# A change to a kernel

A Trainium2 kernel in raw Bass. Each change is traced through the code before it is run; then its result is given, and at the end why.

## The inputs

From the reference program:

~~~python
kernel_name = 'mk_recurrent_d1_jaxref_r8_281d79'
~~~

The reference program's inputs, by name, type and shape:

~~~text
L0_attn_x: float32 [16, 256, 128]
L0_attn_Wq: float32 [128, 128]
L0_attn_Aq: float32 [128, 8]
L0_attn_Bq: float32 [8, 128]
L0_attn_Wk: float32 [128, 128]
L0_attn_Ak: float32 [128, 8]
L0_attn_Bk: float32 [8, 128]
L0_attn_Wv: float32 [128, 128]
L0_attn_Av: float32 [128, 8]
L0_attn_Bv: float32 [8, 128]
L0_attn_Wp: float32 [128, 128]
L0_ffn_W1: float32 [8, 128, 512]
L0_ffn_b1: float32 [8, 512]
L0_ffn_W2: float32 [8, 512, 128]
L0_ffn_b2: float32 [8, 128]
L0_ffn_Wr: float32 [128, 8]
L0_ffn_br: float32 [8]
~~~

## The kernel

This version passes the check below. Parts that the changes do not touch are left out, as marked.

~~~python
from contextlib import ExitStack
import numpy as np
import concourse.bass as bass
import concourse.mybir as mybir
F32 = mybir.dt.float32
BF16 = mybir.dt.bfloat16
I32 = mybir.dt.int32
U32 = mybir.dt.uint32
ALU = mybir.AluOpType
ACT = mybir.ActivationFunctionType
AX = mybir.AxisListType
P = 128
NB, T, D = 16, 256, 128
NT = NB * T // P
H, DH = 16, 8
NP = H // 2
BLK = 64
NBLK = T // BLK
RANK = 8
LORA_SCALE = 16 / RANK
E, HID = 8, 512
VL = BLK + E
NC_H = HID // P
WE = HID + NC_H * D + NC_H
WB = WE + 2 * NC_H
SLOT_TILES = (NB * T + E * (P - 1)) // P
EPS = 1e-5
LN_GROUPS = (slice(0, NT // 4), slice(NT // 4, NT // 2), slice(NT // 2, NT))
NEG = -1e30
PLACES_Q = (slice(0, 3), slice(3, 6, 2), slice(4, 5))
PLACES_K = (slice(2, 5), slice(0, 6, 5), slice(1, 2))
TERMS = 6
CONST_ROW = 48
MAX_ROW = 54
LOADS = 4
UNITS = ([(3, (p, p + 1)) for p in range(0, NP, 2)] + [(2, (p, p + 1)) for p in range(0, NP, 2)]
         + [(1, tuple(range(p, p + 4))) for p in (0, 4)] + [(0, tuple(range(NP)))])
NU = len(UNITS)
PV_AFTER = {1: (0, 1), 3: (2, 3), 5: (4, 5), 7: (6, 7), 8: (8,), 9: (9,), 10: (10,)}
NPV = len(PV_AFTER)
BESIDE = NB - 6
EARLY_UNITS = {b: [(m // NU, m % NU) for m in range(2 * NU * n // (NB - BESIDE), 2 * NU * (n + 1) // (NB - BESIDE))]
               for n, b in enumerate(range(BESIDE, NB))}
CHOSEN = NB - 4
XT_GROUPS = [(0, 3)] + [(t, t + 4) for t in range(3, SLOT_TILES, 4)]
XS_LOADS = ((0, 1), (1, 3), (3, len(XT_GROUPS)))
TURNS = SLOT_TILES // 3
EXPERTS_AFTER, GATE_STEP, GATE_TILES = 4, 5, 2
GATE_CHUNKS = {GATE_STEP + c: (GATE_TILES * c, GATE_TILES * (c + 1)) for c in range(8)} | {13: (16, 20), 14: (20, 28), 15: (28, 32)}
GATHERED = {i: min(4 * (i - EXPERTS_AFTER + 1), NT) for i in range(EXPERTS_AFTER, NB)}
GATE_PIECES = (7, 8, 9, 10)
GATE_STEPS = list(GATE_CHUNKS)
GATE_OF = {n: c for c, (n0, n1) in enumerate(GATE_CHUNKS.values()) for n in range(n0, n1)}
RESIDUAL_STEP = [max(b + 2, GATE_STEPS[GATE_OF[2 * b + 1]]) for b in range(NB)]
def program(nc, x, w_dense, lora, br, w_experts, const_f32, const_bf16, q_const_rows, k_const_rows, out):
    x_tiles = x.rearrange("b (j p) d -> p (b j) d", p=P)
    out_tiles = out.rearrange("b (j p) d -> p (b j) d", p=P)
    qk_dram = nc.dram_tensor("qk_parts", [NB, 2, TERMS, P, T], BF16).ap()
    xs_dram = nc.dram_tensor("sorted_rows", [SLOT_TILES * P, D], F32).ap()
    y_dram = nc.dram_tensor("expert_rows", [SLOT_TILES * P, D], F32).ap()
    const_bf16, q_const_rows, k_const_rows = (a.bitcast(BF16) for a in (const_bf16, q_const_rows, k_const_rows))
    ctx = ExitStack()
    with ctx:
        def sb(name, shape, dt=F32):
            return ctx.enter_context(nc.sbuf_tensor(name, shape, dt))
        def sem(name):
            return ctx.enter_context(nc.semaphore(name))
        bank = [ctx.enter_context(nc.psum_tensor(f"bank{i}", [P, 512], F32)) for i in range(8)]
        cf = sb("cf", [P, 2 * P + 64])
        ident_f = cf[:, 0:P]
        ones_f = cf[:, P:2 * P]
        iota8 = cf[:, 2 * P:2 * P + 8]
        iota_tile = cf[0:1, 2 * P + 8:2 * P + 8 + SLOT_TILES]
        of_half = cf[:, 2 * P + 50:2 * P + 52]
        cb = sb("cb", [P, 2 * BLK + 3 * P], BF16)
        mask_qk = cb[:, 0:BLK]
        mask_kq = cb[:, BLK:2 * BLK]
        ident_b = cb[:, 2 * BLK:2 * BLK + P]
        before_b = cb[:, 2 * BLK + P:2 * BLK + 2 * P]
        ones_b = cb[:, 2 * BLK + 2 * P:2 * BLK + 3 * P]
        dense = sb("dense", [P, 4 * P + E])
        w_raw = dense[:, 0:3 * P].rearrange("p (n d) -> p n d", n=3)
        wp_sb = dense[:, 3 * P:4 * P]
        wr_sb = dense[:, 4 * P:4 * P + E]
        w_eff = sb("w_eff", [P, 2, P])
        w_v = sb("w_v", [P, 2, BLK + E])
        w_v_flat = w_v[:, :, :].rearrange("p a x -> p (a x)")
        lora_sb = sb("lora_sb", [RANK, 7 * P])
        lora_a, lora_b = (lora_sb[:, 3 * n * P:3 * (n + 1) * P].rearrange("p (n d) -> p n d", n=3) for n in range(2))
        b2_sb = lora_sb[:, 6 * P:7 * P]
        br_sb = sb("br_sb", [P, E])
        zeros = sb("zeros", [P, D])
        x_all = sb("x_all", [P, NT, D])
        xn_all = sb("xn_all", [P, NT, D])
        v_all = sb("v_all", [P, NB, NBLK, NP, DH])
        s_all = v_all[:, :, :, :, :].rearrange("p b n h d -> p (b n h d)").rearrange("p (t d) -> p t d", d=D)
        stats = sb("stats", [P, NT, 6])
        ln = sb("ln", [P, 8, NT])
        rstd, nmr = sb("rstd", [P, NT]), sb("nmr", [P, NT])
        xn_slot = sb("xn_slot", [P, 2, 2, D])
        xnT_slot = sb("xnT_slot", [P, 2, T])
        w_slots = sb("w_slots", [P, 3, WB])
        w_slot = [w_slots[:, r] for r in range(3)]
        slots_flat = w_slots[:, :, :].rearrange("p r f -> p (r f)")
# ... lines 105 to 140 left out
        names = """weights_in x_in0 x_in1 x_in2 x_in3 zero_src zeros_out lora_ps w_eff_done experts_in
            crelu c_mm c_row_done c_bc_ps c_bc_done stats_done var_done std_done dve_seq ln_done
            xn_done xn_kept xT_ps xT_done qk_ps lg_ps part1_done rem_done part2_done part3_done v_done lg_done
            qk1_out0 qk1_out1 qk2_out0 qk2_out1 qk3_out0 qk3_out1 const_rows_in diag_zero vd_zero vd_one onehot_done rank_ps slots_done tile_expert_done scattered
            qd_ks_in0 qd_ks_in1 qs_kd_in0 qs_kd_in1 max_in0 max_in1 s_ps max_done mT_ps nmax1 nmax_r nmax2 nmax3 nmaxT_done
# ... lines 146 to 148 left out
        S = {n: sem(n) for n in names}
        def wait(eng, name, value):
            if not isinstance(value, int) or value > 0:
                eng.wait_ge(S[name], value)
        def lens(unit):
            n, pairs = UNITS[unit]
            return n, pairs, BLK * (n + 1)
        def attention_steps(body, eng, experts=None):
            body(0, 0, False)
            with eng.Fori(0, EXPERTS_AFTER // 2) as k:
                body(k * 2 + 1, 1, False)
                body(k * 2 + 2, 0, False)
            if experts:
                experts()
            with eng.Fori(EXPERTS_AFTER // 2, 6) as k:
                body(k * 2 + 1, 1, True)
                body(k * 2 + 2, 0, True)
            for i in (13, 14, 15):
                body(i, i % 2, i in GATE_CHUNKS)
        def has(i, low, high):
            return not isinstance(i, int) or low <= i <= high
        def projection_steps(turn, project, eng, statistics=None, beside=None):
            turn(0, 0, True)
            turn(1, 1, True)
            for b in range(4):
                project(b, b % 2, b < 2)
                if b < 3:
                    turn(b + 2, b % 2, False)
                if statistics and b in (0, 3):
                    statistics(1 + b // 3)
            with eng.Fori(2, BESIDE // 2) as k:
                turn(k * 2 + 1, 1, False)
                project(k * 2, 0, False)
                turn(k * 2 + 2, 0, False)
                project(k * 2 + 1, 1, False)
            for b in range(BESIDE, NB):
                if b + 1 < NB:
                    turn(b + 1, (b + 1) % 2, False)
                project(b, b % 2, False)
                if beside:
                    for n, u in EARLY_UNITS[b]:
                        beside(n, u)
        block = ctx.enter_context(nc.Block())
        @block.sync
        def _(sp):
            for c in range(4):
                tiles = slice(c * NT // 4, (c + 1) * NT // 4)
                sp.dma_start(x_all[:, tiles, :], x_tiles[:, tiles, :]).then_inc(S[f"x_in{c}"], 16)
                if c == 1:
                    for dst, src in ((dense[:, :], w_dense), (lora_sb[:, :], lora), (cf[:, :], const_f32),
                                     (br_sb[:, :], br.partition_broadcast(P)), (cb[:, :], const_bf16)):
                        sp.dma_start(dst, src).then_inc(S["weights_in"], 16)
            stacks = ((q_plain_all, q_diag_all, q_const_rows), (k_plain_all, k_diag_all, k_const_rows))
            const_rows = [slice(64 * a + CONST_ROW, 64 * a + 64) for a in range(2)]
            for plain, diag, src in stacks:
                for a, rows in enumerate(const_rows):
                    sp.dma_start(plain[rows].rearrange("x r p t -> x (r p t)"), src[a]).then_inc(S["const_rows_in"], 16)
            def diag_const_rows():
                sp.wait_ge(S["diag_zero"], 2)
                for plain, diag, src in stacks:
                    for a, rows in enumerate(const_rows):
                        sp.dma_start(diag[rows, :, :, a].rearrange("x r p t -> x (r p) t"),
                                     src[a].rearrange("x (n t) -> x n t", t=T)).then_inc(S["const_rows_in"], 16)
            def store_parts(b, r):
                for part in range(2):
                    sp.wait_ge(S[f"part{part + 1}_done"], b + 1)
                    for s, places in enumerate((PLACES_Q, PLACES_K)):
                        dst = qk_dram[bass.ds(b, 1), s, places[part]].rearrange("o c p t -> p (o c) t")
                        copies = len(range(*places[part].indices(TERMS)))
                        sp.dma_start(dst, parts[:, r, part, s].unsqueeze(1).to_broadcast([P, copies, T])).then_inc(S[f"qk{part + 1}_out{r}"], 16)
            def load_stack(dst, diag, is_q, b, name):
                for a in range(2):
                    src = qk_dram[bass.ds(b, 1), 0 if is_q else 1, :, 64 * a:64 * a + 64].rearrange("o c x t -> (o c) x t")
                    rows = slice(64 * a, 64 * a + CONST_ROW)
                    if diag:
                        sp.dma_start(dst[rows, :, a], src).then_inc(S[name], 16)
                    else:
                        sp.dma_start(dst[rows].rearrange("r p t -> r (p t)"),
                                     src.rearrange("c (d p) t -> c d (p t)", p=NP)).then_inc(S[name], 16)
            def load_for_max(b, r):
                load_stack(q_diag[r], True, True, b, f"qd_ks_in{r}")
                load_stack(k_plain[r], False, False, b, f"qd_ks_in{r}")
            def load_for_probs(b, r):
                load_stack(q_plain[r], False, True, b, f"qs_kd_in{r}")
                load_stack(k_diag[r], True, False, b, f"qs_kd_in{r}")
            def load_max_rows(b, r):
                sp.wait_ge(S["nmaxT_done"], b + 1)
                for a in range(2):
                    rows = slice(64 * a + MAX_ROW, 64 * a + MAX_ROW + 3)
                    sp.dma_start(q_plain[r][rows], nmaxT[r][:, a * T:(a + 1) * T]).then_inc(S[f"max_in{r}"], 16)
            def store_batches(k0, k1):
                with sp.Fori(k0, k1) as k:
                    for r in range(2):
                        store_parts(k * 2 + r, r)
            store_batches(0, 2)
            diag_const_rows()
            store_batches(2, 3)
            sp.wait_ge(S["const_rows_in"], 16 * 8)
            for r in range(2):
                sp.wait_ge(S[f"qk3_out{r}"], 16)
                sp.wait_ge(S[f"qk1_out{r}"], 32)
                sp.wait_ge(S[f"qk2_out{r}"], 32)
            load_for_max(0, 0)
            store_batches(3, 5)
            load_for_max(1, 1)
            store_batches(5, 7)
            load_for_probs(0, 0)
            store_parts(NB - 2, 0)
            load_max_rows(0, 0)
            sp.wait_ge(S["qk3_out0"], 32)
            sp.wait_ge(S["qk1_out0"], 64)
            sp.wait_ge(S["qk2_out0"], 64)
            load_for_max(2, 0)
            store_parts(NB - 1, 1)
            for r in range(2):
                sp.wait_ge(S[f"qk3_out{r}"], 16 * NB // 2)
                sp.wait_ge(S[f"qk1_out{r}"], 32 * NB // 2)
                sp.wait_ge(S[f"qk2_out{r}"], 32 * NB // 2)
            def load_expert(e):
                sp.dma_start(w_all[:, bass.ds(e, 1), 0:WE].rearrange("p o f -> p (o f)"),
                             w_experts[bass.ds(e, 1)].rearrange("o p f -> (o p) f")).then_inc(S["experts_in"], 16)
            def store_out(b0, b1):
                sp.wait_ge(S["res_done"], b1)
                tiles = slice(2 * b0, 2 * b1)
                sp.dma_start(out_tiles[:, tiles, :], s_all[:, tiles, :]).then_inc(S["stored"], 16)
            def step(i, r, gate):
                if has(i, 0, 14):
                    wait(sp, "st_ps", i * NU)
                    load_for_probs(i + 1, 1 - r)
                if has(i, 0, 12):
                    sp.wait_ge(S["s_ps"], (i + 2) * NU)
                    load_for_max(i + 3, 1 - r)
                if has(i, 0, 14):
                    load_max_rows(i + 1, 1 - r)
                if isinstance(i, int) and i == 0:
                    sp.wait_ge(S["zero_src"], 1)
                    sp.dma_start(xs_dram.rearrange("(p r) d -> p r d", p=P),
                                 zeros[:, :].unsqueeze(1).to_broadcast([P, SLOT_TILES, D])).then_inc(S["zeros_out"], 16)
                if not isinstance(i, int) and not gate:
                    for n in range(2):
                        load_expert(i * 2 + n - 2)
                if isinstance(i, int) and i >= 13:
                    store_out(*{13: (0, 8), 14: (8, 10), 15: (10, 13)}[i])
            def experts():
                sp.wait_ge(S["scattered"], 16 * NT)
                rows = xs_dram.rearrange("(t p) d -> p t d", p=P)
                for c, (g0, g1) in enumerate(XS_LOADS):
                    if c == 1:
                        sp.wait_ge(S["pv_ps"], (EXPERTS_AFTER + 1) * NPV)
                    t0, t1 = XT_GROUPS[g0][0], XT_GROUPS[g1 - 1][1]
                    dst = y_slot[:, :, :] if c == 0 else xs_all[:, t0:t1, :]
                    sp.dma_start(dst, rows[:, t0:t1, :]).then_inc(S[f"xs_in{c}"], 16)
                def store_y(t, r):
                    sp.wait_ge(S["y_done"], t + 1)
                    sp.dma_start(y_dram[bass.ds(t * P, P), :], y_slot[:, r, :]).then_inc(S[f"y_out{r}"], 16)
                with sp.Fori(0, TURNS) as k:
                    for r in range(3):
                        store_y(k * 3 + r, r)
            attention_steps(step, sp, experts)
            for b in (13, 14, 15):
                store_out(b, b + 1)
            sp.wait_ge(S["stored"], 6 * 16)
        @block.gpsimd
        def _(pool):
            pool.memset(zeros[:, :], 0.0).then_inc(S["zero_src"], 1)
            for diag in (q_diag_all, k_diag_all):
                pool.memset(diag[:, :, :, :, :], 0.0).then_inc(S["diag_zero"], 1)
            for r in range(2):
                pool.memset(v_diag[r][:, :, :, :], 0.0).then_inc(S["vd_zero"], 1)
            pool.wait_ge(S["vd_zero"], 2)
            pool.wait_ge(S["weights_in"], 16 * 5)
# ... lines 320 to 322 left out
            def third_part(b, r, first):
                if not first:
                    pool.wait_ge(S[f"qk3_out{r}"], (b - r) * 8)
                pool.wait_ge(S["part2_done"], b + 1)
                pool.tensor_tensor(parts[:, r, 2], rem[:, r].rearrange("p (s t) -> p s t", s=2), parts[:, r, 1], ALU.subtract).then_inc(S["part3_done"], 1)
                pool.wait_ge(S["part3_done"], b + 1)
                pool.wait_ge(S["vd_one"], 2)
                both = qk_dram[bass.ds(b, 1)].rearrange("o s c p t -> p (o s c) t")
                first, second = PLACES_Q[2].start, TERMS + PLACES_K[2].start
                pool.dma_start(both[:, first:second + 1:second - first], parts[:, r, 2]).then_inc(S[f"qk3_out{r}"], 16)
            def spread_v(b, r):
                v = v_all[:, bass.ds(b, 1)].rearrange("p o n h d -> p (o n h) d")
                pool.tensor_tensor(v_halves[r][:, :, :, 0:DH], v.unsqueeze(2).to_broadcast([P, NBLK * NP, 2, DH]),
                                   of_half.unsqueeze(1).unsqueeze(3).to_broadcast([P, NBLK * NP, 2, DH]),
                                   ALU.mult).then_inc(S["vdiag_done"], 1)
            def beside(n, u):
                if u == NU // 2:
                    spread_v(n, n)
            projection_steps(lambda b, r, first: None, third_part, pool, None, beside)
            def scatter(tiles):
                for n in tiles:
                    pool.indirect_dma_start(xs_dram[:, :], bass.IndirectOffsetOnAxis(slot_of[:, n:n + 1], axis=0),
                                            xn_all[:, n, :], None).then_inc(S["scattered"], 16)
            def gather(tiles):
                for n in tiles:
                    pool.indirect_dma_start(y_tok[:, n, :], None, y_dram[:, :],
                                            bass.IndirectOffsetOnAxis(slot_of[:, n:n + 1], axis=0)).then_inc(S["gathered"], 16)
            def pre_gate(c):
                n0, n1 = GATE_CHUNKS[GATE_STEPS[c]]
                pool.tensor_tensor(y_tok[:, n0:n1, :], y_tok[:, n0:n1, :],
                                   c_bc[:, :].unsqueeze(1).to_broadcast([P, n1 - n0, D]), ALU.add).then_inc(S["fz"], 1)
            def gate_product(c):
                n0, n1 = GATE_CHUNKS[GATE_STEPS[c]]
                pool.wait_ge(S["fr"], len(GATE_PIECES) * (c + 1))
                pool.tensor_tensor(y_tok[:, n0:n1, :], y_tok[:, n0:n1, :],
                                   gate_e[GATE_STEPS[c] % 2][:, 0:(n1 - n0) * D].rearrange("p (j d) -> p j d", d=D), ALU.mult).then_inc(S["fg"], 1)
            def residual(b):
                tiles = slice(2 * b, 2 * b + 2)
                pool.wait_ge(S["s_done"], b + 1)
                pool.wait_ge(S["fg"], GATE_OF[2 * b + 1] + 1)
                pool.tensor_tensor(s_all[:, tiles, :], s_all[:, tiles, :], y_tok[:, tiles, :], ALU.mult).then_inc(S["fs"], 1)
                pool.wait_ge(S["fs"], b + 1)
                pool.tensor_tensor(s_all[:, tiles, :], s_all[:, tiles, :], x_all[:, tiles, :], ALU.add).then_inc(S["res_done"], 1)
            for i in range(NB):
                for b in {0: (), EXPERTS_AFTER: (i + 1, i + 2), EXPERTS_AFTER + 1: ()}.get(i, (i + 1,)):
                    if b < NB:
                        wait(pool, "pv_ps", (b - 1) * NPV)
                        spread_v(b, b % 2)
                if i == 0:
                    pool.wait_ge(S["slots_done"], 1)
                    pool.wait_ge(S["zeros_out"], 16)
                    pool.wait_ge(S["xn_kept"], NB)
                if i < EXPERTS_AFTER:
                    scatter(range(i * NT // EXPERTS_AFTER, (i + 1) * NT // EXPERTS_AFTER))
                if i == EXPERTS_AFTER:
                    pool.wait_ge(S["c_bc_done"], 1)
                    for r in range(3):
                        pool.wait_ge(S[f"y_out{r}"], 16 * TURNS)
                    gather(range(GATE_TILES))
                if i + 1 in GATE_CHUNKS:
                    pool.wait_ge(S["gathered"], 16 * GATHERED.get(i - 1, GATE_TILES))
                    pre_gate(GATE_STEPS.index(i + 1))
                if i >= EXPERTS_AFTER:
                    gather(range(GATHERED.get(i - 1, GATE_TILES), GATHERED[i]))
                if i in GATE_CHUNKS:
                    gate_product(GATE_STEPS.index(i))
                for b in range(NB):
                    if RESIDUAL_STEP[b] == i:
                        residual(b)
            for b in range(NB):
                if RESIDUAL_STEP[b] >= NB:
                    residual(b)
        @block.scalar
        def _(act):
            def deviation(group):
                g = LN_GROUPS[group]
                act.wait_ge(S["var_done"], group + 1)
                act.activation(ln[:, 4, g], ln[:, 3, g], ACT.Sqrt).then_inc(S["std_done"], 1)
            deviation(0)
            def turn_x(b, r, first):
                act.wait_ge(S["xT_ps"], b + 1)
                if not first:
                    act.wait_ge(S["lg_ps"], b - 1)
                act.activation(xnT_slot[:, r, :], bank[r][:, 0:T], ACT.Copy).then_inc(S["xT_done"], 1)
                act.wait_ge(S["xn_done"], 2 * b + 2)
                act.activation(xn_all[:, bass.ds(b * 2, 2), :], xn_slot[:, r], ACT.Copy).then_inc(S["xn_kept"], 1)
            def evacuate(b, r, first):
                act.wait_ge(S["qk_ps"], b + 1)
                if not first:
                    act.wait_ge(S[f"qk1_out{r}"], (b - r) * 16)
                act.activation(parts[:, r, 0], bank[2 + r][:, :].rearrange("p (s t) -> p s t", s=2), ACT.Copy).then_inc(S["part1_done"], 1)
                act.wait_ge(S["lg_ps"], b + 1)
                act.activation(v_all[:, bass.ds(b, 1)].rearrange("p o n h d -> p (o n) (h d)"),
                               bank[4 + r][:, 0:NBLK * VL].rearrange("p (n x) -> p n x", x=VL)[:, :, 0:BLK], ACT.Copy).then_inc(S["v_done"], 1)
                act.wait_ge(S["rem_done"], b + 1)
                if not first:
                    act.wait_ge(S[f"qk2_out{r}"], (b - r) * 16)
                act.activation(parts[:, r, 1], rem[:, r].rearrange("p (s t) -> p s t", s=2), ACT.Copy).then_inc(S["part2_done"], 1)
            def max_rows(b, r):
                act.wait_ge(S["mT_ps"], b + 1)
                if has(b, 2, 15):
                    act.wait_ge(S[f"max_in{r}"], (b - r) * 16)
                act.activation(nmaxT[r][:, :], bank[5][0:3 * NP, :], ACT.Copy).then_inc(S["nmaxT_done"], 1)
            def early(n, u):
                if (n, u) == (1, 2):
                    max_rows(0, 0)
            projection_steps(turn_x, evacuate, act, deviation, early)
            def out_o2T(b):
                act.wait_ge(S["o2T_ps"], b + 1)
                act.activation(o2T[:, :], bank[7][:, 0:2 * P], ACT.Copy).then_inc(S["o2T_done"], 1)
            def out_s(b):
                act.wait_ge(S["s_out_ps"], b + 1)
                act.activation(s_all[:, bass.ds(b * 2, 2), :], bank[7][:, 2 * P:4 * P].rearrange("p (j d) -> p j d", d=D),
                               ACT.Copy).then_inc(S["s_done"], 1)
            def gate_exp(i, r):
                if isinstance(i, int):
                    (n0, n1), c = GATE_CHUNKS[i], GATE_STEPS.index(i)
                    tiles, width = slice(n0, n1), n1 - n0
                else:
                    c = i - GATE_STEP
                    tiles, width = bass.ds(c * GATE_TILES, GATE_TILES), GATE_TILES
                act.wait_ge(S["fz"], c + 1)
                act.wait_ge(S["y_done"], SLOT_TILES)
                act.activation(gate_e[r][:, 0:width * D].rearrange("p (j d) -> p j d", d=D), y_tok[:, tiles, :],
                               ACT.Exp, scale=-1.0).then_inc(S["fe"], 1)
            def step(i, r, gate):
                for u in range(NU):
                    n, pairs, ln_u = lens(u)
                    w = ln_u * len(pairs)
                    act.wait_ge(S["st_ps"], i * NU + u + 1)
                    wait(act, "pv_ps", i * NPV)
                    act.activation(probs[:, u, 0:w], bank[2 + (u + r) % 2][:, 0:w], ACT.Exp).then_inc(S["exp_done"], 1)
                    if has(i, 0, 14) and u == 4:
                        max_rows(i + 1, 1 - r)
                    if has(i, 1, 15):
                        if u == 7:
                            out_o2T(i - 1)
                        if u == 9:
                            out_s(i - 1)
                    if gate and u == 5:
                        gate_exp(i, r)
                act.wait_ge(S["pv_ps"], (i + 1) * NPV)
                wait(act, "otok_ps", i)
                act.activation(oT[:, :], bank[4][:, :], ACT.Copy).then_inc(S["oT_done"], 1)
            def experts():
                act.wait_ge(S["experts_in"], 16 * E)
                act.activation(rb1[:, :, :], w_all[:, :, HID + NC_H * D:WE], ACT.Relu).then_inc(S["crelu"], 1)
                act.wait_ge(S["tile_expert_done"], 1)
                act.wait_ge(S["bias_done"], 2)
                def turn_xs(g):
                    t0, t1 = XT_GROUPS[g]
                    act.wait_ge(S["xsT_ps"], g + 1)
                    act.activation(xs_all[:, t0:t1, :], bank[6 + g % 2][:, 0:(t1 - t0) * P].rearrange("p (t d) -> p t d", d=D),
                                   ACT.Copy).then_inc(S["xsT_done"], 1)
                def copy_weights(t, r):
                    e = act.value_load(tile_expert[0:1, bass.ds(t, 1)], min_val=0, max_val=E - 1)
                    wait(act, "y_ps", t - 2)
                    act.activation(w_slot[r], w_all[:, bass.ds(e, 1), :].rearrange("p o f -> p (o f)"), ACT.Copy).then_inc(S["w_done"], 1)
                copy_weights(0, 0)
                turn_xs(0)
                turn_xs(1)
                copy_weights(1, 1)
                act.wait_ge(S["c_mm"], 1)
                act.activation(c_row[:, :], bank[5][0:1, 0:D], ACT.Copy).then_inc(S["c_row_done"], 1)
                for g in range(2, len(XT_GROUPS)):
                    turn_xs(g)
                    if g == 2:
                        act.wait_ge(S["c_bc_ps"], 1)
# ... lines 491 to 499 left out
        def _(dve):
            seq = [0]
            def then(ins):
                seq[0] += 1
                ins.then_inc(S["dve_seq"], 1)
                dve.wait_ge(S["dve_seq"], seq[0])
            def moments(c):
                dve.wait_ge(S[f"x_in{c}"], 16)
                for n in range(c * NT // 4, (c + 1) * NT // 4):
                    last = dve.bn_stats(stats[:, n, :], x_all[:, n, :])
                then(last)
# ... lines 511 to 537 left out
            def normalise(b, r, first):
                if not first:
                    dve.wait_ge(S["xT_ps"], b - 1)
                    dve.wait_ge(S["xn_kept"], b - 1)
                for j in range(2):
                    tile = bass.ds(b * 2 + j, 1)
                    dve.tensor_scalar(xn_slot[:, r, j, :], x_all[:, tile, :].rearrange("p o d -> p (o d)"),
                                      rstd[:, tile], nmr[:, tile], ALU.mult, ALU.add).then_inc(S["xn_done"], 1)
            def remainder(b, r, first):
                dve.wait_ge(S["part1_done"], b + 1)
                if not first:
                    dve.wait_ge(S["part3_done"], b - 1)
                dve.tensor_tensor(rem[:, r].rearrange("p (s t) -> p s t", s=2), bank[2 + r][:, :].rearrange("p (s t) -> p s t", s=2),
                                  parts[:, r, 0], ALU.subtract).then_inc(S["rem_done"], 1)
                dve.wait_ge(S["v_done"], b + 1)
                dve.tensor_tensor(logits[:, bass.ds(b * 2, 2), :], bank[4 + r][:, 0:NBLK * VL].rearrange("p (j x) -> p j x", x=2 * VL)[:, :, BLK:VL],
                                  br_sb[:, :].unsqueeze(1).to_broadcast([P, 2, E]), ALU.add).then_inc(S["lg_done"], 1)
            def unit_max(b, r, u, first_bank=0):
                n, pairs, ln_u = lens(u)
                dve.wait_ge(S["s_ps"], b * NU + u + 1)
                dve.tensor_reduce(row_max[r][:, n, pairs[0]:pairs[-1] + 1],
                                  bank[first_bank + (u + r) % 2][:, 0:ln_u * len(pairs)].rearrange("p (c k) -> p c k", k=ln_u),
                                  AX.X, ALU.max).then_inc(S["max_done"], 1)
            def max_parts(b, r):
                dve.wait_ge(S["max_done"], (b + 1) * NU)
                if has(b, 2, 15):
                    dve.wait_ge(S["mT_ps"], b - 1)
                dve.tensor_scalar(nmax[r][:, :, 0, :], row_max[r][:, :, :], -1.0, None, ALU.mult).then_inc(S["nmax1"], 1)
                dve.wait_ge(S["nmax1"], b + 1)
                dve.scalar_tensor_tensor(nmax_rem[:, :, :], row_max[r][:, :, :], -1.0, nmax[r][:, :, 0, :],
                                         ALU.mult, ALU.subtract).then_inc(S["nmax_r"], 1)
                dve.wait_ge(S["nmax_r"], b + 1)
                dve.tensor_copy(nmax[r][:, :, 1, :], nmax_rem[:, :, :]).then_inc(S["nmax2"], 1)
                dve.wait_ge(S["nmax2"], b + 1)
                dve.tensor_tensor(nmax[r][:, :, 2, :], nmax_rem[:, :, :], nmax[r][:, :, 1, :], ALU.subtract).then_inc(S["nmax3"], 1)
            shape = [P, NT, E]
            m3 = [rt[:, c, :].rearrange("p (n e) -> p n e", e=E) for c in range(6)]
            def choose(b0, b1):
                n = slice(2 * b0, 2 * b1)
                some = [P, 2 * (b1 - b0), E]
                iota3 = iota8.unsqueeze(1).to_broadcast(some)
                dve.wait_ge(S["lg_done"], b1)
                then(dve.tensor_reduce(r32[:, 0, n], logits[:, n, :], AX.X, ALU.max))
                then(dve.tensor_tensor(m3[0][:, n, :], logits[:, n, :], r32[:, 0, n].unsqueeze(2).to_broadcast(some), ALU.is_equal))
                then(dve.tensor_tensor(m3[0][:, n, :], m3[0][:, n, :], iota3, ALU.mult))
                then(dve.tensor_reduce(r32[:, 1, n], m3[0][:, n, :], AX.X, ALU.min))
                dve.tensor_tensor(onehot_b[:, n, :], iota3, r32[:, 1, n].unsqueeze(2).to_broadcast(some), ALU.is_equal).then_inc(S["onehot_done"], 1)
# ... lines 585 to 587 left out
            for b in range(4):
# ... lines 589 to 592 left out
                if b in (1, 2):
                    moments(b + 1)
            with dve.Fori(2, BESIDE // 2) as k:
                for r in range(2):
                    normalise(k * 2 + 2 + r, r, False)
                    remainder(k * 2 + r, r, False)
            for b in range(BESIDE, NB):
                if b + 2 < NB:
                    normalise(b + 2, b % 2, False)
                remainder(b, b % 2, False)
                if b == CHOSEN:
                    choose(0, CHOSEN)
                for n, u in EARLY_UNITS[b]:
                    unit_max(n, n, u, 6)
                    if u == NU - 1:
                        max_parts(n, n)
            choose(CHOSEN, NB)
            def running_counts():
                dve.wait_ge(S["rank_ps"], 2)
                dve.memset(r32[:, 2, :], 0.0)
                then(dve.tensor_copy(m3[1], bank[7][:, NT * E:2 * NT * E].rearrange("p (n e) -> p n e", e=E)))
                for e in range(E):
                    last = dve.tensor_tensor_scan(m3[2][:, :, e], m3[1][:, :, e], r32[:, 2, :], 0.0, ALU.add, ALU.add)
                then(last)
            def segments():
                then(dve.tensor_scalar(r8[:, 0, :], m3[2][:, NT - 1, :], float(P - 1), None, ALU.add))
                then(dve.tensor_copy(r8i[:, 0, :], r8[:, 0, :]))
                then(dve.tensor_scalar(r8i[:, 1, :], r8i[:, 0, :], P.bit_length() - 1, None, ALU.arith_shift_right))
                then(dve.tensor_copy(r8[:, 1, :], r8i[:, 1, :]))
                then(dve.tensor_tensor_scan(r8[:, 2, :], r8[:, 1, :], r32[:, 2, 0:E], 0.0, ALU.add, ALU.add))
                then(dve.tensor_tensor(r8[:, 3, :], r8[:, 2, :], r8[:, 1, :], ALU.subtract))
                then(dve.tensor_scalar(r8[:, 4, :], r8[:, 3, :], float(P), None, ALU.mult))
            def token_slots():
                then(dve.tensor_tensor(m3[3], m3[2], m3[1], ALU.subtract))
                then(dve.tensor_tensor(m3[4], bank[7][:, 0:NT * E].rearrange("p (n e) -> p n e", e=E), m3[3], ALU.add))
                then(dve.tensor_tensor(m3[5], m3[4], r8[:, 4, :].unsqueeze(1).to_broadcast(shape), ALU.add))
                then(dve.tensor_tensor(m3[4], m3[5], onehot_b[:, :, :], ALU.mult))
                then(dve.tensor_reduce(r32[:, 3, :], m3[4], AX.X, ALU.add))
                dve.tensor_copy(slot_of[:, :], r32[:, 3, :]).then_inc(S["slots_done"], 1)
            def tile_experts():
                te_shape = [1, SLOT_TILES, E]
                then(dve.tensor_tensor(te_cmp[:, :, :], iota_tile.unsqueeze(2).to_broadcast(te_shape),
                                       r8[0:1, 2, :].unsqueeze(1).to_broadcast(te_shape), ALU.is_ge))
                then(dve.tensor_reduce(te_f[:, 0, :], te_cmp[:, :, :], AX.X, ALU.add))
                then(dve.tensor_scalar(te_f[:, 1, :], te_f[:, 0, :], float(E - 1), None, ALU.min))
                dve.tensor_copy(tile_expert[:, :], te_f[:, 1, :]).then_inc(S["tile_expert_done"], 1)
            def divide(b):
                dve.wait_ge(S["otok_ps"], b + 1)
                ov = bank[6][:, :].rearrange("p (c k) -> p c k", k=16)
                wait(dve, "o2T_ps", b)
                dve.reciprocal(rz[:, :], ov[:, :, DH]).then_inc(S["rz_done"], 1)
                dve.wait_ge(S["rz_done"], b + 1)
                dve.tensor_tensor(o_tok[:, :, :].rearrange("p j (c d) -> p (j c) d", d=DH), ov[:, :, 0:DH],
                                  rz[:, :].unsqueeze(2).to_broadcast([P, 2 * H, DH]), ALU.mult).then_inc(S["otok_done"], 1)
            def gate_recip(i, r, u):
                c, n = (GATE_STEPS.index(i), GATE_CHUNKS[i][1] - GATE_CHUNKS[i][0]) if isinstance(i, int) else (i - GATE_STEP, GATE_TILES)
                e = gate_e[r][:, 0:n * D]
                if u == 6:
                    dve.wait_ge(S["fe"], c + 1)
                    dve.tensor_scalar(e, e, 1.0, None, ALU.add).then_inc(S["fd"], 1)
                    dve.wait_ge(S["fd"], c + 1)
                if u in GATE_PIECES:
                    w, q = n * D // len(GATE_PIECES), GATE_PIECES.index(u)
                    piece = e[:, q * w:(q + 1) * w]
                    dve.reciprocal(piece, piece).then_inc(S["fr"], 1)
            ROUTING = {3: running_counts, 5: segments, 7: token_slots, 9: tile_experts}
            def step(i, r, gate):
                for u in range(NU):
                    if has(i, 0, 13):
                        unit_max(i + 2, r, u)
                    if u == 3 and has(i, 1, 15):
                        divide(i - 1)
                    if gate:
                        gate_recip(i, r, u)
                    if isinstance(i, int) and i == 0 and u in ROUTING:
                        ROUTING[u]()
                if has(i, 0, 13):
                    max_parts(i + 2, r)
            def relu(t, r):
                dve.wait_ge(S["h_ps"], t + 1)
                wait(dve, "y_ps", t - 2)
                for c in range(NC_H):
                    last = dve.tensor_scalar(hT[:, r, c, :], bank[r][:, c * P:(c + 1) * P], w_slot[r][:, WE + c:WE + c + 1],
                                             w_slot[r][:, WE + NC_H + c:WE + NC_H + c + 1], ALU.max, ALU.add)
                last.then_inc(S["h_done"], 1)
            def keep_y(t, r, turn):
                dve.wait_ge(S["y_ps"], t + 1)
                if turn is not None:
                    dve.wait_ge(S[f"y_out{r}"], turn * 16)
                dve.tensor_copy(y_slot[:, r, :], bank[3 + r][:, 0:D]).then_inc(S["y_done"], 1)
            def experts():
                dve.wait_ge(S["experts_in"], 16 * E)
                b1 = w_all[:, :, HID + NC_H * D:WE]
                dve.tensor_scalar(w_all[:, :, WE:WE + NC_H], b1, -1.0, None, ALU.mult).then_inc(S["bias_done"], 1)
                dve.tensor_scalar(w_all[:, :, WE + NC_H:WB], b1, 0.0, None, ALU.min).then_inc(S["bias_done"], 1)
                relu(0, 0)
                for t in (1, 2):
                    relu(t, t)
                    keep_y(t - 1, t - 1, None)
                relu(3, 0)
                keep_y(2, 2, None)
                for t in (4, 5):
                    relu(t, t - 3)
                    keep_y(t - 1, t - 4, 1)
                with dve.Fori(2, TURNS) as k:
                    relu(k * 3, 0)
                    keep_y(k * 3 - 1, 2, k - 1)
                    for r in (1, 2):
                        relu(k * 3 + r, r)
                        keep_y(k * 3 + r - 1, r - 1, k)
                keep_y(SLOT_TILES - 1, 2, TURNS - 1)
            attention_steps(step, dve, experts)
            divide(NB - 1)
        @block.tensor
        def _(pe):
            pe.wait_ge(S["zero_src"], 1)
            cold = zeros[:, :].bitcast(BF16)
            for n in range(16):
                pe.matmul(bank[7][:, :], cold[:, 0:P], cold.unsqueeze(1).to_broadcast([P, 2, 2 * D]), start=True, stop=True)
            pe.wait_ge(S["weights_in"], 16 * 5)
            for n in range(3):
                last = pe.matmul(bank[0][:, n * P:(n + 1) * P], lora_b[:, n, :], lora_a[:, n, :], start=(n == 0), stop=True,
                                 skip_group_check=True)
            last.then_inc(S["lora_ps"], 1)
            pe.wait_ge(S["w_eff_done"], 1)
            def turn(b, r, first):
                pe.wait_ge(S["xn_done"], 2 * b + 2)
                if not first:
                    pe.wait_ge(S["xT_done"], b - 1)
                for j in range(2):
                    last = pe.transpose(bank[r][:, j * P:(j + 1) * P], xn_slot[:, r, j, :], ident_f)
                last.then_inc(S["xT_ps"], 1)
            def project(b, r, first):
                pe.wait_ge(S["xT_done"], b + 1)
                if not first:
                    pe.wait_ge(S["rem_done"], b - 1)
                by_block = xnT_slot[:, r, :].rearrange("p (k i) -> p i k", k=NBLK)
                for n in range(2):
                    last = pe.matmul(bank[2 + r][:, n * T:(n + 1) * T], w_eff[:, n, :], by_block, start=(n == 0),
                                     stop=True, skip_group_check=True)
                last.then_inc(S["qk_ps"], 1)
                if not first:
                    pe.wait_ge(S["v_done"], b - 1)
                    pe.wait_ge(S["lg_done"], b - 1)
                if isinstance(b, int) and b == NB - 1:
                    pe.wait_ge(S["nmaxT_done"], 1)
                for n in range(NBLK):
                    for a in range(2):
                        w0, w1 = ((0, BLK + E), (BLK, 2 * BLK + E))[a] if a == n % 2 else ((0, BLK), (BLK + E, 2 * BLK + E))[a]
                        c0 = n * VL + w0 - a * (BLK + E)
                        last = pe.matmul(bank[4 + r][64 * a:64 * a + 64, c0:c0 + w1 - w0], xnT_slot[:, r, n * BLK:(n + 1) * BLK],
                                         w_v_flat[:, w0:w1], start=(n == 0), stop=True, skip_group_check=True)
                last.then_inc(S["lg_ps"], 1)
            def count():
                pe.wait_ge(S["onehot_done"], 2)
                oh = onehot_b[:, :, :].rearrange("p n e -> p (n e)")
                pe.matmul(bank[7][:, 0:NT * E], before_b, oh, start=True, stop=True, skip_group_check=True).then_inc(S["rank_ps"], 1)
                pe.matmul(bank[7][:, NT * E:2 * NT * E], ones_b, oh, start=True, stop=True, skip_group_check=True).then_inc(S["rank_ps"], 1)
            def blocks(columns, low, high):
                return columns.rearrange("p (i k) -> p i k", k=NBLK)[:, :, low:high]
            def max_scores(b, r, u, first_bank=0):
                n, pairs, ln_u = lens(u)
                if u == 0:
                    pe.wait_ge(S[f"qd_ks_in{r}"], (b - r) * (LOADS * 8) + LOADS * 16)
                wait(pe, "max_done", b * NU + u - 1)
                ps = bank[first_bank + (u + r) % 2]
                for c, p in enumerate(pairs):
                    pe.matmul(ps[:, c * ln_u:(c + 1) * ln_u], q_diag[r][:, p].rearrange("x h t -> x (h t)")[:, n::NBLK], blocks(k_plain[r][:, p, :], 0, n + 1),
                              start=(c == 0), stop=False, skip_group_check=True)
                pe.matmul(ps[:, 0:ln_u * len(pairs)].rearrange("p (c k) -> p c k", k=ln_u)[:, :, n::n + 1], ident_b,
                          mask_qk.unsqueeze(1).to_broadcast([P, len(pairs), BLK]), start=False, stop=True,
                          skip_group_check=True).then_inc(S["s_ps"], 1)
            def scores(b, r, u):
                n, pairs, ln_u = lens(u)
                kb = NBLK - 1 - n
                if u == 0:
                    pe.wait_ge(S[f"qs_kd_in{r}"], (b - r) * (LOADS * 8) + LOADS * 16)
                    pe.wait_ge(S[f"max_in{r}"], (b - r) * 16 + 32)
                wait(pe, "exp_done", b * NU + u - 1)
                ps = bank[2 + (u + r) % 2]
                for c, p in enumerate(pairs):
                    pe.matmul(ps[:, c * ln_u:(c + 1) * ln_u], k_diag[r][:, p].rearrange("x h t -> x (h t)")[:, kb::NBLK], blocks(q_plain[r][:, p, :], kb, NBLK),
                              start=(c == 0), stop=False, skip_group_check=True)
                pe.matmul(ps[:, 0:ln_u * len(pairs)].rearrange("p (c k) -> p c k", k=ln_u)[:, :, 0::n + 1], ident_b,
                          mask_kq.unsqueeze(1).to_broadcast([P, len(pairs), BLK]), start=False, stop=True,
                          skip_group_check=True).then_inc(S["st_ps"], 1)
            def values(b, r, u):
                if u == 1:
                    pe.wait_ge(S["vdiag_done"], b + 1)
                    wait(pe, "oT_done", b)
                pe.wait_ge(S["exp_done"], b * NU + u + 1)
                for w in PV_AFTER[u]:
                    n, pairs, ln_u = lens(w)
                    kb = NBLK - 1 - n
                    for c, p in enumerate(pairs):
                        j, g = p % 4, p // 4
                        by_block = bank[4][32 * j:32 * j + 32, g * T:(g + 1) * T].rearrange("p (k i) -> p i k", k=NBLK)
                        last = pe.matmul(by_block[:, :, kb:NBLK], v_diag[r][:, kb, p, :],
                                         probs[:, w, c * ln_u:(c + 1) * ln_u], start=(kb == 0 and g == 0), stop=(kb == NBLK - 1),
                                         skip_group_check=True)
                last.then_inc(S["pv_ps"], 1)
            def turn_max(b, r):
                pe.wait_ge(S["nmax3"], b + 1)
                wait(pe, "nmaxT_done", b)
                for n in range(NBLK):
                    last = pe.matmul(bank[5][0:3 * NP, n::NBLK], nmax[r][:, n].rearrange("p c h -> p (c h)"), ident_b, start=(n == 0),
                                     stop=True, skip_group_check=True)
                last.then_inc(S["mT_ps"], 1)
            def turn_o(b):
                pe.wait_ge(S["oT_done"], b + 1)
                wait(pe, "otok_done", b)
                for j in range(2):
                    for g in range(2):
                        last = pe.transpose(bank[6][:, (j * 2 + g) * P:(j * 2 + g + 1) * P], oT[:, g * T + j * P:g * T + (j + 1) * P], ident_f)
                last.then_inc(S["otok_ps"], 1)
            def turn_o_back(b):
                pe.wait_ge(S["otok_done"], b + 1)
                wait(pe, "s_done", b)
                for j in range(2):
                    last = pe.transpose(bank[7][:, j * P:(j + 1) * P], o_tok[:, j, :], ident_f)
                last.then_inc(S["o2T_ps"], 1)
            def out_project(b):
                pe.wait_ge(S["o2T_done"], b + 1)
                for j in range(2):
                    last = pe.matmul(bank[7][:, (2 + j) * P:(3 + j) * P], o2T[:, j * P:(j + 1) * P], wp_sb[:, :],
                                     start=True, stop=True, skip_group_check=True)
                last.then_inc(S["s_out_ps"], 1)
            def early(n, u):
                max_scores(n, n, u, 6)
                if (n, u) == (1, 1):
                    pe.wait_ge(S["v_done"], NB - 2)
                    pe.wait_ge(S["lg_done"], NB - 2)
                    turn_max(0, 0)
            projection_steps(turn, project, pe, None, early)
            pe.wait_ge(S["xT_done"], NB)
            pe.wait_ge(S["rem_done"], NB)
            pe.wait_ge(S["v_done"], NB)
            pe.wait_ge(S["lg_done"], NB)
            def step(i, r, gate):
                for u in range(NU):
                    scores(i, r, u)
                    if has(i, 0, 13):
                        max_scores(i + 2, r, u)
                    if u - 1 in PV_AFTER:
                        values(i, r, u - 1)
                    if has(i, 0, 14) and u == 3:
                        turn_max(i + 1, 1 - r)
                    if isinstance(i, int) and i == 0 and u == 2:
                        count()
                    if has(i, 1, 15):
                        if u == 1:
                            turn_o(i - 1)
                        if u == 6:
                            turn_o_back(i - 1)
                        if u == 8:
                            out_project(i - 1)
                values(i, r, NU - 1)
            def experts():
                b = EXPERTS_AFTER
                pe.wait_ge(S["max_done"], (b + 3) * NU)
                pe.wait_ge(S["exp_done"], (b + 1) * NU)
                pe.wait_ge(S["oT_done"], b + 1)
                pe.wait_ge(S["nmaxT_done"], b + 2)
                pe.wait_ge(S["s_done"], b)
                def add_row():
                    pe.wait_ge(S["crelu"], 1)
                    for e in range(E):
                        for c in range(NC_H):
                            pe.matmul(bank[5][0:1, 0:D], rb1[:, e, c:c + 1], w_all[:, e, HID + c * D:HID + (c + 1) * D],
                                      start=(e == 0 and c == 0), stop=False)
                    pe.matmul(bank[5][0:1, 0:D], ones_f[0:E, 0:1], b2_sb, start=False, stop=True).then_inc(S["c_mm"], 1)
                def spread_row():
                    pe.wait_ge(S["c_row_done"], 1)
                    pe.matmul(bank[5][:, D:2 * D], ones_f[0:1, :], c_row[:, :], start=True, stop=True).then_inc(S["c_bc_ps"], 1)
                def turn_xs(g):
                    t0, t1 = XT_GROUPS[g]
                    pe.wait_ge(S[f"xs_in{[g0 <= g < g1 for g0, g1 in XS_LOADS].index(True)}"], 16)
                    wait(pe, "xsT_done", g - 1)
                    for t in range(t0, t1):
                        rows = y_slot[:, t, :] if g == 0 else xs_all[:, t, :]
                        last = pe.transpose(bank[6 + g % 2][:, (t - t0) * P:(t - t0 + 1) * P], rows, ident_f)
                    last.then_inc(S["xsT_ps"], 1)
                def hidden(t, r):
                    pe.wait_ge(S["xsT_done"], 1 if isinstance(t, int) else len(XT_GROUPS))
                    pe.wait_ge(S["w_done"], t + 1)
                    wait(pe, "h_done", t - 2)
                    for c in range(NC_H):
                        last = pe.matmul(bank[r][:, c * P:(c + 1) * P], w_slot[r][:, c * P:(c + 1) * P],
                                         xs_all[:, bass.ds(t, 1), :].rearrange("p o d -> p (o d)"), start=(c == 0),
                                         stop=True, skip_group_check=True)
                    last.then_inc(S["h_ps"], 1)
                def output(t, r):
                    pe.wait_ge(S["h_done"], t + 1)
                    wait(pe, "y_done", t - 2)
                    for c in range(NC_H):
                        last = pe.matmul(bank[3 + r][:, 0:D], hT[:, r, c, :], w_slot[r][:, HID + c * D:HID + (c + 1) * D],
                                         start=(c == 0), stop=(c == NC_H - 1))
                    last.then_inc(S["y_ps"], 1)
# ... lines 891 to 914 left out
    def bf16_bits(a):
        u = np.asarray(a, np.float32).view(np.uint32)
        return ((u + 0x7fff + ((u >> 16) & 1)) >> 16).astype(np.uint16)
    def value(bits):
        return (bits.astype(np.uint32) << 16).view(np.float32)
# ... lines 920 to 933 left out
    cut, rest = [], rise
# ... lines 935 to 944 left out
def kernel(L0_attn_x, L0_attn_Wq, L0_attn_Aq, L0_attn_Bq, L0_attn_Wk, L0_attn_Ak, L0_attn_Bk, L0_attn_Wv, L0_attn_Av,
# ... lines 946 to 948 left out
    def pair_order(w):
        w = np.asarray(w)
        return w.reshape(w.shape[0], NP, 2, DH).transpose(0, 2, 3, 1).reshape(w.shape[0], H * DH)
    def halves(w):
        w = np.asarray(w)
        return w.reshape(w.shape[0], NP, 2, DH).transpose(0, 2, 1, 3).reshape(w.shape[0], H * DH)
# ... lines 955 to 966 left out
    }
    arrays = {n: np.ascontiguousarray(a) for n, a in arrays.items()}
    nc = bacc.Bacc("TRN2", target_bir_lowering=False, num_devices=1)
    args = [nc.dram_tensor(n, a.shape, mybir.dt.from_np(a.dtype), kind="ExternalInput").ap() for n, a in arrays.items()]
    out = nc.dram_tensor("out", (NB, T, D), F32, kind="ExternalOutput").ap()
# ... lines 972 to 975 left out
~~~

## The check

Each version is built for the chip and then run in the instruction-level simulator with its race detector on. The run must end, and the outputs must be finite and agree with the reference within bounds. A version can fail by a data race, a semaphore race, a deadlock, NaN or inf, wrong values, a read of memory that it has not written, or a refusal by the build. The simulator fills memory that was never written with NaN and refuses most reads of bytes that still belong to an earlier tile. The race detector takes semaphore waits and drains, with what follows from them, as order. Queue order serves between TensorE's matmuls and transposes, except in the row-tile case below; on another engine it does not order a compute instruction's write after an earlier compute instruction's read, whatever the distance. It also counts as data races, when nothing orders them, two engines on one PSUM bank and 32-partition quadrant, reads included; two matmuls from different row tiles of one tiling mode into one bank and quadrant; and two Pool instructions in which different Q7 cores both read or both write the same 16 partitions, the cores being counted from each operand's start partition. A wait on an engine's compute instruction covers its earlier compute instructions. Most reads of SBUF or PSUM bytes last written under another tensor's name are refused, padding included.

## Change 1, to the kernel above

~~~diff
--- before.py
+++ after.py
@@ -38,7 +38,7 @@
 NU = len(UNITS)
 PV_AFTER = {1: (0, 1), 3: (2, 3), 5: (4, 5), 7: (6, 7), 8: (8,), 9: (9,), 10: (10,)}
 NPV = len(PV_AFTER)
-BESIDE = NB - 6
+BESIDE = NB - 8
 EARLY_UNITS = {b: [(m // NU, m % NU) for m in range(2 * NU * n // (NB - BESIDE), 2 * NU * (n + 1) // (NB - BESIDE))]
                for n, b in enumerate(range(BESIDE, NB))}
 CHOSEN = NB - 4
@@ -240,19 +240,20 @@
                 with sp.Fori(k0, k1) as k:
                     for r in range(2):
                         store_parts(k * 2 + r, r)
-            store_batches(0, 2)
+            store_batches(0, 1)
             diag_const_rows()
-            store_batches(2, 3)
+            store_batches(1, 2)
             sp.wait_ge(S["const_rows_in"], 16 * 8)
             for r in range(2):
                 sp.wait_ge(S[f"qk3_out{r}"], 16)
                 sp.wait_ge(S[f"qk1_out{r}"], 32)
                 sp.wait_ge(S[f"qk2_out{r}"], 32)
             load_for_max(0, 0)
-            store_batches(3, 5)
+            store_batches(2, 4)
             load_for_max(1, 1)
-            store_batches(5, 7)
+            store_batches(4, 6)
             load_for_probs(0, 0)
+            store_batches(6, 7)
             store_parts(NB - 2, 0)
             load_max_rows(0, 0)
             sp.wait_ge(S["qk3_out0"], 32)
@@ -424,7 +425,7 @@
                     act.wait_ge(S[f"max_in{r}"], (b - r) * 16)
                 act.activation(nmaxT[r][:, :], bank[5][0:3 * NP, :], ACT.Copy).then_inc(S["nmaxT_done"], 1)
             def early(n, u):
-                if (n, u) == (1, 2):
+                if (n, u) == (1, 1):
                     max_rows(0, 0)
             projection_steps(turn_x, evacuate, act, deviation, early)
             def out_o2T(b):
@@ -715,6 +716,7 @@
                                  skip_group_check=True)
             last.then_inc(S["lora_ps"], 1)
             pe.wait_ge(S["w_eff_done"], 1)
+            last_odd = (next(b for b, units in EARLY_UNITS.items() if (1, 1) in units) - 1) // 2 * 2 + 1
             def turn(b, r, first):
                 pe.wait_ge(S["xn_done"], 2 * b + 2)
                 if not first:
@@ -734,7 +736,7 @@
                 if not first:
                     pe.wait_ge(S["v_done"], b - 1)
                     pe.wait_ge(S["lg_done"], b - 1)
-                if isinstance(b, int) and b == NB - 1:
+                if isinstance(b, int) and b == last_odd + 2:
                     pe.wait_ge(S["nmaxT_done"], 1)
                 for n in range(NBLK):
                     for a in range(2):
@@ -820,8 +822,8 @@
             def early(n, u):
                 max_scores(n, n, u, 6)
                 if (n, u) == (1, 1):
-                    pe.wait_ge(S["v_done"], NB - 2)
-                    pe.wait_ge(S["lg_done"], NB - 2)
+                    pe.wait_ge(S["v_done"], last_odd + 1)
+                    pe.wait_ge(S["lg_done"], last_odd + 1)
                     turn_max(0, 0)
             projection_steps(turn, project, pe, None, early)
             pe.wait_ge(S["xT_done"], NB)
~~~

### Trace

1. Hunks in order.
 - `BESIDE = NB - 8`: 8 instead of 10; reshapes `EARLY_UNITS` and the `Fori(2, BESIDE // 2)` loops on Pool, ACT, DVE and PE.
 - SP: stores regrouped as batches 0-1, diag const rows, 2-3, waits, load max 0, 4-7, load max 1, 8-11, load probs 0, 12-13, 14, max rows 0. Touches `q_diag`, `k_plain`, `q_plain`, `k_diag`, `qk*_out*`, `part*_done`.
 - ACT `early`: `max_rows(0, 0)` at (1, 1) instead of (1, 2); bank 5, `nmaxT[0]`.
 - PE: new Python integer `last_odd`.
 - PE `project`: `nmaxT_done` wait at `b == last_odd + 2`.
 - PE `early`: `v_done` and `lg_done` thresholds become `last_odd + 1`.

2. Unit table. NU = 4+4+2+1 = 11. `22*n//8` gives 0, 2, 5, 8, 11, 13, 16, 19, 22. So b=8: (0,0-1); 9: (0,2-4); 10: (0,5-7); 11: (0,8-10); 12: (1,0-1); 13: (1,2-4); 14: (1,5-7); 15: (1,8-10). All 22 units appear once and in order. With the old 6-way split, (1,1) fell in b=13, giving `last_odd` 13, thresholds 14 = NB-2 and guard 15 = NB-1, so the new formula reproduces the old constants. Now (1,1) is in b=12: (12-1)//2*2+1 = 11, thresholds 12, guard at project(13).

3. Are all batches covered by the shorter loops? In `projection_steps` the static part does projects 0-3 and turns 0-4. k=2 gives turn 5, project 4, turn 6, project 5; k=3 gives turn 7, project 6, turn 8, project 7. The tail at b=8 does turn 9, project 8, and at b=15 no turn. DVE: k=2 normalises 6, 7 and does remainders 4, 5; k=3 normalises 8, 9 with remainders 6, 7; the tail starts at normalise(10), remainder(8). The static DVE lines are partly left out, but the loop starts at k=2 as before. Nothing is skipped or doubled.

4. Bank 5. `turn_max(0,0)` writes `bank[5][0:3 * NP, n::NBLK]` after project(12). Its last earlier writer is project(11), since 4 + 11%2 = 5. Readers of that result are ACT evacuate(11) (`v_done` reaches 12) and DVE remainder(11) (`lg_done` reaches 12). The waits at 12 cover both. Next writer is project(13), which waits `nmaxT_done` 1, incremented by the ACT copy out of bank 5, before its bank-5 matmuls. project(13) then starts fresh groups per partition half, so cleared bits in quadrant 0 do no harm. The Trainium skill's PSUM page forbids two engines on one bank and quadrant at once; the semaphores keep PE, ACT and DVE apart here.

5. Does ACT wait in a circle? ACT at b=12: turn_x(13), evacuate(12), then `max_rows(0,0)` waiting for `mT_ps` 1. PE produces it after project(12) and (1,1), before project(13). Had it stayed at (1,2) in b=13, it would sit behind evacuate(13), which needs `lg_ps` 14, which needs `nmaxT_done`. At (1,1) that circle does not exist. What PE needs for `turn_max`: `nmax3` 1, from `max_parts(0,0)` in DVE b=11; `max_done` 11 for (1,1), from unit (0,10) in b=11; `qd_ks_in1` 64. None needs ACT past evacuate(11).

6. DVE at b=12: normalise(14) needs `xT_ps` 13 (turn 12, PE b=11) and `xn_kept` 13 (turn_x(12)). remainder(12) needs `part1_done` and `v_done` 13, and evacuate(12) waits `rem_done` 13 in between, which the subtraction gives before DVE waits for `v_done`. `choose(0, 12)` needs `lg_done` 12. At b=13 turn(14) needs `xn_done` 30, from normalise(14); project(13) needs `xT_done` 14, from turn_x(13), which ACT issues before `max_rows`. No cycle.

7. First early units. PE at b=8: turn(9), project(8), then (0,0) on bank 6, (0,1) on bank 7; their `max_done` thresholds are -1 and 0, no wait needed because no printed reader of those banks precedes. (0,2) at b=9 waits 1, which DVE gives after remainder(8). DVE unit indices follow the same table. The last, (1,10) at b=15, waits 20.

8. SP: is data stored before it is loaded? The waits are `qk3_out{r}` 16 and `qk1/2_out{r}` 32, after stores 0-3 are issued. Could batch 2's increments satisfy 32 for batch 0? Batch 2's store follows `part1_done` 3, and evacuate(2) first waits `qk1_out0` (2-0)*16 = 32; parts 2 and 3 are gated likewise ((b-r)*8 = 16 on Pool). So the count can only come from batches 0 and 1.

9. SP deadlock. Store 4 now follows the const and qk waits. ACT evacuate(4) needs `qk1_out0` 64, batch 2, already stored before those waits. evacuate(6) needs batch 4, in `store_batches(2, 4)`. `diag_const_rows` waits `diag_zero` 2 from Pool's opening memsets. PE at b=8 needs `qd_ks_in0` 64: four DMAs issued before store 4. (1,0) at b=12 needs load_for_max(1,1), issued before store 8. `load_max_rows(0,0)` waits `nmaxT_done` 1 after store 14; evacuate(15) needs `qk1_out1` 224 = seven stores of 32 through batch 13, issued earlier. Batches 0-14 are each stored once there, 15 by the unchanged line.

10. Memory under the earlier loads. Diag memsets precede SP's `diag_zero` wait; const rows occupy rows 48-63 of each half, loads rows 0-47; `const_rows_in` 128 precedes all loads. load_for_max(2,0) overwriting `q_diag[0]` still follows `nmaxT_done` 1, which implies all batch-0 max scores were read. Buffer declarations are left out, but the const rows already wrote these same tensors from the start.

11. Pool: (0,5) now at b=10, so `spread_v(0,0)` follows third_part(10). It waits for no `v_done` itself, but `part2_done` 11 covers ACT's earlier v copy of batch 0; `vd_one` 2 was waited for. (1,5) stays at b=14. `vdiag_done` order is 0 then 1.

12. `max_in0`, `nmaxT[0]`: batch 0 takes no WAR wait and is the first user. `count()` on bank 7 still comes after `max_done` 23. `turn_max(1,1)` in step 0 waits `nmaxT_done` 1 and follows `v_done` and `lg_done` 16.

13. Weighing: no race, cycle, or stale read emerged. The riskiest new access is the earlier `turn_max(0,0)` into bank 5, closed by `pe.wait_ge(S["lg_done"], last_odd + 1)` with its `v_done` twin, and on the other side by the `nmaxT_done` wait at project(13). The change is expected to pass.

Verdict before the run: it passes the check (chance of passing: 92 in 100).

### Result

The version passed the check.

## Why change 1 passed

A near version deadlocked:

~~~text
DeadlockException: Deadlock detected!
simulate(): machine quiescent with 46 timeline(s) still parked — deadlock:
  core 0 I-1347: parked on SemWait { wait: SyncWait { sync_type: semaphore, id: 125, ant_name: Some("lg_ps"), wait_mode: sem_ge_imm, wait_value: Some(14), wait_reg: None }, receive_overhead_ns: 8 }
  core 0 I-2430: parked on SemWait { wait: SyncWait { sync_type: semaphore, id: 130, ant_name: Some("v_done"), wait_mode: sem_ge_imm, wait_value: Some(14), wait_reg: None }, receive_overhead_ns: 7 }
[cut]
~~~

From that version to this one:

~~~diff
--- before.py
+++ after.py
@@ -426,5 +426,5 @@
                 act.activation(nmaxT[r][:, :], bank[5][0:3 * NP, :], ACT.Copy).then_inc(S["nmaxT_done"], 1)
             def early(n, u):
-                if (n, u) == (1, 2):
+                if (n, u) == (1, 1):
                     max_rows(0, 0)
             projection_steps(turn_x, evacuate, act, deviation, early)
~~~

The change is sound because the ACT copy out of bank 5 moves together with the PE's transpose into it. With `BESIDE = NB - 8`, `EARLY_UNITS` puts (1,1) at b=12 and (1,2) at b=13. `turn_max(0, 0)` therefore runs after project(12), and project(13), whose second group of matmuls writes `bank[4 + r]` = bank 5, waits for `nmaxT_done` 1 before that group. The line `if (n, u) == (1, 1):` makes ACT run `max_rows(0, 0)` at b=12, after evacuate(12), so that increment needs nothing of project(13).

The near version kept (1, 2). There ACT reaches `max_rows(0, 0)` only after evacuate(13), which waits `lg_ps` 14. That comes from project(13), which waits `nmaxT_done` 1. The message shows `lg_ps` parked at 14, ACT's evacuate(13), and `v_done` parked at 14, likely DVE's remainder(13) behind it. PE's park on `nmaxT_done` is not in the printed part, but the code gives it.

In the starting kernel m=12 and m=13 both fell at b=13 and the guard stood at project(15), so (1, 2) was harmless. The deciding rule is from the code: each engine issues its stream in order and a wait needs its increment.

On a chip. No chip run of this version is shown, and a pass in the simulator leaves that open.

The trace in hindsight. The forecast was right. Step 5 decided it: it worked out the very circle of the near version, evacuate(13) on `lg_ps` 14 behind `nmaxT_done`, and showed that (1, 1) removes it. Step 6 has one slip that changes nothing: evacuate(12) waits `rem_done` 13 after its `v_done` increment, not between `part1_done` and `v_done`. The recounts hold: (1,1) is m=12, hence b=12; `last_odd` is 11; `max_done` 11 for (1,1); 224 is seven stores of 32; `count()` follows `max_done` 23. Steps 3 and 10 rest in part on left-out lines, the static DVE loop and the buffer declarations; the pass settles both for the simulator, as it does the regrouped SP stores of steps 8 and 9.

To carry over. When a change re-slices which loop trip each work unit falls in, recompute the trip of every hook keyed to a unit on each engine, and check that the consumer that frees a PSUM bank is issued before its own engine waits on the matmul that is held for that bank.
